# A change to a kernel

A Trainium2 kernel in raw Bass. Each change is traced through the code before it is run; then its result is given, and at the end why.

## The inputs

From the reference program:

~~~python
kernel_name = 'mk_adj_preln_d2_adj_r2_772926'
_drawn_inputs = setup_inputs
def setup_inputs(seed: int=0):
    np.random.seed(seed)
    _w = jnp.asarray
    def _rec_inputs():
        import jax
        import jax.numpy as jnp
        _gk = jax.random.key(seed)
        x = -0.0005207 + 1.001 * jax.random.normal(jax.random.fold_in(_gk, 1), (8192, 128), jnp.float32)
        _a = jax.random.bernoulli(jax.random.fold_in(_gk, 2), 0.000976562, (8192, 8192))
        _a = jnp.logical_or(_a, jnp.swapaxes(_a, -1, -2))
        _a = jnp.logical_or(_a, jnp.eye(8192, dtype=bool))
        _af = _a.astype(jnp.float32)
        adj = _af
        return (x, adj)
    x, adj = _rec_inputs()
    def _L0_gnn_setup():
        import jax, jax.numpy as jnp
        import numpy as np
        N = 4096
        IN_F = 128
        OUT_F = 128
        ATTN_DIM = 2
        NEG_INF = -1e+18
        key = jax.random.key(seed)
        k1, k2, k3, k4, k5 = jax.random.split(key, 5)
        node_feats = jax.random.normal(k1, (N, IN_F), dtype=jnp.float32)
        Ahat = (jax.random.uniform(k2, (N, N)) < 0.01).astype(jnp.float32)
        Ahat = Ahat.at[jnp.arange(N), jnp.arange(N)].set(1.0)
        bound_w = 1.0 / np.sqrt(IN_F)
        bound_wa = 1.0 / np.sqrt(OUT_F)
        bound_a = 1.0 / np.sqrt(2 * ATTN_DIM)
        w = jax.random.uniform(k3, (IN_F, OUT_F), minval=-bound_w, maxval=bound_w, dtype=jnp.float32)
        w_a = jax.random.uniform(k4, (OUT_F, ATTN_DIM), minval=-bound_wa, maxval=bound_wa, dtype=jnp.float32)
        a = jax.random.uniform(k5, (2 * ATTN_DIM, 1), minval=-bound_a, maxval=bound_a, dtype=jnp.float32)
        return {'node_feats': node_feats, 'Ahat': Ahat, 'w': w, 'w_a': w_a, 'a': a}
    _L0_gnn_all = _L0_gnn_setup()
    _L0_gnn_in = {k: v for k, v in _L0_gnn_all.items() if k in ('w', 'w_a', 'a')}
    del _L0_gnn_all
    def _L1_gnn_setup():
        import jax, jax.numpy as jnp
        import numpy as np
        N, F_IN, F_OUT = (4096, 128, 128)
        key = jax.random.key(seed)
        k1, k2, k3, k4 = jax.random.split(key, 4)
        X = jax.random.normal(k1, (N, F_IN), dtype=jnp.float32)
        A = jax.random.uniform(k2, (N, N), dtype=jnp.float32)
        W = jax.random.normal(k3, (F_OUT, F_IN), dtype=jnp.float32) * (1.0 / np.sqrt(F_IN))
        b = jax.random.normal(k4, (F_OUT,), dtype=jnp.float32) * 0.01
        return {'X': X, 'A': A, 'W': W, 'b': b}
    _L1_gnn_all = _L1_gnn_setup()
    _L1_gnn_in = {k: v for k, v in _L1_gnn_all.items() if k in ('W', 'b')}
    del _L1_gnn_all
    return {'x': x, 'adj': adj, 'L0_gnn_w': _L0_gnn_in['w'], 'L0_gnn_w_a': _L0_gnn_in['w_a'], 'L0_gnn_a': _L0_gnn_in['a'], 'L1_gnn_W': _L1_gnn_in['W'], 'L1_gnn_b': _L1_gnn_in['b']}
def setup_inputs(seed=0):
    import zlib
    import numpy as np
    out = dict(_drawn_inputs(seed))
    spreads = {}
    factors = {'L0_gnn_w_a': 8.0, 'L0_gnn_a': 8.0, 'L1_gnn_b': 6.058}
    for name, (base, spread) in spreads.items():
        noise = np.random.default_rng([zlib.crc32(name.encode()), seed]).standard_normal(out[name].shape)
        drawn = base * np.exp(spread * noise) if base else spread * noise
        out[name] = jnp.asarray(drawn.astype(out[name].dtype))
    for name, factor in factors.items():
        out[name] = (out[name] * factor).astype(out[name].dtype)
    return out
~~~

## The kernel

This version passes the check below. Parts that the changes do not touch are left out, as marked.

~~~python
from contextlib import ExitStack
import math
import numpy as np
import concourse.bass as bass
from concourse import mybir
F32, F16, BF16 = mybir.dt.float32, mybir.dt.float16, mybir.dt.bfloat16
U8, U16, U32, I32 = mybir.dt.uint8, mybir.dt.uint16, mybir.dt.uint32, mybir.dt.int32
ALU = mybir.AluOpType
ACT = mybir.ActivationFunctionType
AX = mybir.AxisListType
P = 128
N = 8192
D = 128
T = N // P
BL = 4
SB = T // BL
IW = BL * P
CT = 4
CH = T // CT
OCT = 8
NSTAGE = 4
NMASK = 4
ACT_MASKS = range(3, CH, 2)
EPS = 1e-5
# ... lines 25 to 27 left out
ROUND = float(3 << 22)
TOP = 60
BUCKETS = 3
LOW = TOP - 30 * BUCKETS + 1
M_SCALE = 1024.0
SPREAD = (30 * BUCKETS - 1) * math.log(2.0) - 1.5
NV0 = 2 * D + 2 + BUCKETS
BOUND = 2.0 ** 14 / (math.sqrt(D) * 1.42)
GROUPS = [(0, 1, 0), (1, 1, 0), (2, 1, 1), (3, 1, 1)] + [(2 * p, 2, p) for p in range(2, SB // 2)]
EARLY = [(e + 1) // 2 for e in range(SB - 1)] + [0]
FIRST_L1 = 1
ROW_STEPS = 5
PLACES = {0: [], 1: [13], 2: [-1, 13], 3: [-1, 7, 13], 4: [-1, 3, 7, 13], 5: [-1, 3, 7, 10, 13],
          6: [-1, 2, 4, 7, 10, 13], 7: [-1, 2, 4, 6, 8, 11, 13]}
ROW_PLACES = {
    "act": [dict(evac=0, low=1, sqrt=2, relu=3, store=4, turn=6, high=9),
            dict(evac=2, low=0, sqrt=4, relu=5, store=6, turn=8, high=12)],
    "dve": [dict(low=1, sums=1, stats=2, scales=3, v=9), dict(low=0, sums=2, stats=3, scales=4, v=11)],
    "pe": [dict(turn=5, weigh=7), dict(turn=5, weigh=7)],
}
LATE = 2
def row_parts(engine, octets, c):
    return [k for k, at in ROW_PLACES[engine][octets >= LATE].items() if at == c]
LATE_OCTETS = [(s, o) for s in range(SB) for o in range(EARLY[s], SB // 2)]
def row_order(engine):
    return sorted(ROW_PLACES[engine][0], key=ROW_PLACES[engine][0].get)
def act_masks_through(s, c):
    return len(ACT_MASKS) * s + sum(k <= c for k in ACT_MASKS)
def octets_before(s, first, octets):
    return sum(k // 2 for k in range(first)) + (s - first) * octets
def octets_through_late(s):
    return sum(EARLY) + sum(SB // 2 - o for o in EARLY[:s + 1])
def build(nc, ins, outs):
    adj, x_in, w_in, wT_in, waT_in, a_in, WT_in, b_in = ins
    out = outs
    att_dram = nc.dram_tensor("att_scratch", (P, SB, BL, D), F32, kind="Internal").ap()
    y_dram = nc.dram_tensor("y_scratch", (P, SB, BL, D), F32, kind="Internal").ap()
    ctx = ExitStack()
    def sb(name, shape, dt):
        return ctx.enter_context(nc.sbuf_tensor(name, shape, dt))
    def sem(name):
        return ctx.enter_context(nc.semaphore(name))
    bits = sb("bits", [P, SB, OCT * IW], U8)
    V0 = sb("V0", [P, T, NV0], F16)
    V1 = sb("V1", [P, T, 2 * D], F16)
# ... lines 73 to 75 left out
    unp = sb("unp", [P, 2, 2, OCT * IW // 2], F16)
# ... lines 77 to 79 left out
    yb = sb("yb", [P, BL, D], F32)
    low = sb("low", [P, BL, D], F32)
    ident = sb("ident", [P, P], F32)
    WT = sb("WT", [P, D], F32)
# ... lines 84 to 86 left out
    dall = sb("dall", [P, T], F32)
    sig = sb("sig", [P, 8], F32)
# ... lines 89 to 102 left out
    own = sb("own", [P, BL, D], F32)
    wide_f = sb("wide_f", [P, 1], I32)
    attg = sb("attg", [P, BL, D], F32)
# ... lines 106 to 108 left out
    H = low_half.rearrange("p (t f) -> p t f", f=D)
    X = high_half.rearrange("p (t f) -> p t f", f=D)
    v1f = V1[:, :, :].rearrange("p t f -> p (t f)").bitcast(F32)
    hT = [v1f[:, 512 * k:512 * k + 512] for k in range(2)]
    at = [1024]
    def small(n):
        a = at[0]
        at[0] += n
        return v1f[:, a:a + n]
# ... lines 118 to 154 left out
    ps0 = ctx.enter_context(nc.psum_tensor("ps0", [P, BL, 512], F32))
    ps1 = ctx.enter_context(nc.psum_tensor("ps1", [P, 2, 512], F32))
    psT = ctx.enter_context(nc.psum_tensor("psT", [P, 512], F32))
    psH = ctx.enter_context(nc.psum_tensor("psH", [P, 512], F32))
# ... lines 159 to 175 left out
    mean_cp = sem("mean_cp")
# ... lines 177 to 212 left out
    unpacked = sem("unpacked")
    l1_octet = sem("l1_octet")
# ... lines 215 to 229 left out
    v1_ready = sem("v1_ready")
    l1_low = sem("l1_low")
    l1_scaled = sem("l1_scaled")
    biased = sem("biased")
    own_ready = sem("own_ready")
    own_added = sem("own_added")
# ... lines 236 to 238 left out
    dall_done = sem("dall_done")
    l1_sum = sem("l1_sum")
    y_ready = sem("y_ready")
    y_stored = sem("y_stored")
    tail_x = [sem(f"tail_x{k}") for k in range(2)]
    tail_low = sem("tail_low")
    tail_sum = sem("tail_sum")
    tail_scaled = sem("tail_scaled")
    tail_out = sem("tail_out")
    out_stored = [sem(f"out_stored{k}") for k in range(2)]
    def wait(eng, s, value):
        if not isinstance(value, int) or value > 0:
            eng.wait_ge(s, value)
    def superblocks(eng, body):
        for first, count, octets in GROUPS:
            if count == 1:
                body(first, first, octets)
            else:
                with eng.Fori(first, first + count) as s:
                    body(s, first, octets)
    def wide(v):
        return v.unsqueeze(2).broadcast_to([P, v.shape[1], D])
    def per_block(v):
        return v.unsqueeze(1).broadcast_to([P, BL, D])
    def tail_ps(s):
        return ps0[:, 2 * (s % 2):2 * (s % 2) + 2, :]
    def tail_part(s):
        return ev[:, :, D * (s % 2):D * (s % 2) + D]
    def copy_products(copy, g):
        src = setH[g % 2][:, :, 0:2 * (D + 1)].rearrange("p a (b f) -> p a b f", b=2)
        copy(H[:, 4 * g:4 * g + 4, :].rearrange("p (a b) f -> p a b f", b=2), src[:, :, :, 0:D])
        copy(f[:, 4 * g:4 * g + 4].rearrange("p (a b) -> p a b", b=2), src[:, :, :, D]).then_inc(
            hp_cp if g < 8 else hp_cp2, 1)
# ... lines 272 to 275 left out
    def _(sp):
        for q in range(4):
            sp.dma_start(X[:, 16 * q:16 * q + 16, :],
                         x_in[:, 4 * q:4 * q + 4].rearrange("p s b f -> p (s b) f")).then_inc(x_part[q], 16)
            if q == 0:
                for dst, src in [(wG[:, 0:D], w_in), (wTt, wT_in), (waT[0:2, :], waT_in), (a2[0:2, :], a_in),
                                 (WT[:, :], WT_in), (bias[:, :], b_in)]:
                    sp.dma_start(dst, src).then_inc(weights_in, 16)
        for c in range(NSTAGE):
            sp.dma_start(stage[:, c, :], adj[0, c]).then_inc(adj_landed[c], 16)
        sp.wait_ge(wide_known, 1)
        wide_sp = sp.value_load(wide_f[0:1, 0:1], min_val=0, max_val=1)
        with sp.If(wide_sp > 0):
            with sp.Fori(0, SB) as s:
                for sweep in range(2):
                    with sp.Fori(0, CH) as c:
                        sp.wait_ge(g_free, 2 * CH * s + CH * sweep + c + 1)
                        sp.dma_start(g_adj, adj[s, c]).then_inc(g_landed, 16)
                sp.wait_ge(g_att, s + 1)
                sp.dma_start(att_dram[:, s], attg[:, :, :]).then_inc(g_stored, 16)
            sp.wait_ge(g_stored, 16 * SB + 1)
        def body(s, first, octets):
            for c in range(CH):
                n = CH * s + c
                if not (isinstance(s, int) and n < NSTAGE):
                    wait(sp, mask_ready, n - NSTAGE + 1)
                    wait(sp, byte_ready, n - NSTAGE + 1)
                    sp.dma_start(stage[:, c % NSTAGE, :], adj[s, c]).then_inc(adj_landed[c % NSTAGE], 16)
                if c == 13:
                    wait(sp, biased, s)
                    sp.dma_start(xb[:, :, :], x_in[:, s]).then_inc(x_loaded, 16)
                    with sp.If(wide_sp > 0):
                        wait(sp, att_used, s)
                        sp.dma_start(attg[:, :, :], att_dram[:, s]).then_inc(att_loaded, 16)
        superblocks(sp, body)
        for s in range(SB + 2):
            if s < SB:
                if s == 0:
                    sp.wait_ge(y_stored, 16 * SB)
                    sp.wait_ge(own_ready, SB)
                if s >= 2:
                    sp.wait_ge(out_stored[s % 2], 16 * (s // 2))
                sp.dma_start([xb, num][s % 2][:, :, :], y_dram[:, s]).then_inc(tail_x[s % 2], 16)
            if 1 <= s <= SB:
                sp.wait_ge(tail_out, s)
                sp.dma_start(out[:, s - 1], [xb, num][(s - 1) % 2][:, :, :]).then_inc(out_stored[(s - 1) % 2], 16)
        for k in range(2):
            sp.wait_ge(out_stored[k], 16 * SB // 2)
    @block.gpsimd
    def _(pool):
        nc.gpsimd.memset(ident[:], 0.0).then_inc(pool_consts, 1)
        nc.gpsimd.memset(one[:, :], 1.0)
        pool.wait_ge(pool_consts, 1)
        nc.gpsimd.affine_select(out=ident[:], in_=ident[:], compare_op=ALU.not_equal, fill=1.0, base=0,
                                pattern=[[-1, P]], channel_multiplier=1).then_inc(pool_consts, 1)
        for b in range(BUCKETS):
            nc.gpsimd.memset(cw[:, b:b + 1], 2.0 ** -(TOP - 14 - 30 * b)).then_inc(pool_consts, 1)
        for q in range(4):
            pool.wait_ge(var_done, q + 1)
            nc.gpsimd.tensor_tensor(X[:, 16 * q:16 * q + 16, :], X[:, 16 * q:16 * q + 16, :],
                                    mv[:, 16 * q:16 * q + 16, 0].unsqueeze(2).broadcast_to([P, 16, D]),
                                    ALU.subtract).then_inc(centred, 1)
        pool.wait_ge(kmax_done, 1)
        nc.gpsimd.partition_all_reduce(ext_all, ext, P, bass.bass_isa.ReduceOp.max).then_inc(kall_done, 1)
        for q in range(4):
            pool.wait_ge(v0_hi, q + 1)
            nc.gpsimd.tensor_tensor(V0[:, 16 * q:16 * q + 16, D:2 * D], X[:, 16 * q:16 * q + 16, :],
                                    V0[:, 16 * q:16 * q + 16, 0:D], ALU.subtract).then_inc(v0_lo, 1)
        def rows(s):
            e = s - 1
            if not (isinstance(s, int) and s - 2 < FIRST_L1):
                pool.wait_ge(l1_sum, s - 2)
                nc.gpsimd.tensor_tensor(low[:, :, :], low[:, :, :], wide(dback[:, :]), ALU.mult).then_inc(l1_scaled, 1)
                pool.wait_ge(l1_scaled, s - 2)
                pool.wait_ge(own_added, s - 1)
                nc.gpsimd.tensor_tensor(yb[:, :, :], yb[:, :, :], low[:, :, :], ALU.add).then_inc(y_ready, 1)
            pool.wait_ge(z_ready, e + 1)
            if isinstance(s, int):
                pool.wait_ge(mean_cp, 1)
            nc.gpsimd.tensor_tensor(ev[:, :, 0:D], wide(zero_row[:, :]), per_block(meanh[:, :]),
                                    ALU.mult).then_inc(zrow_done, 1)
            with pool.If(wide_pool > 0):
                pool.wait_ge(att_loaded, 16 * (e + 1))
                pool.wait_ge(row_step, ROW_STEPS * (e + 1))
                nc.gpsimd.tensor_tensor(num[:, :, :], attg[:, :, :],
                                        one[:, :].unsqueeze(2).broadcast_to([P, BL, D]), ALU.mult).then_inc(att_used, 1)
                pool.wait_ge(att_used, e + 1)
            pool.wait_ge(x_loaded, 16 * (e + 1))
            pool.wait_ge(zrow_done, e + 1)
            nc.gpsimd.tensor_tensor(xb[:, :, :], xb[:, :, :], ev[:, :, 0:D], ALU.add).then_inc(xz_ready, 1)
            pool.wait_ge(h_ready, e + 1)
            wait(pool, y_stored, 16 * e)
            nc.gpsimd.tensor_tensor(yb[:, :, :], xb[:, :, :], per_block(bias[:, :]), ALU.add).then_inc(biased, 1)
            pool.wait_ge(v1_hi, e + 1)
            nc.gpsimd.tensor_tensor(V1s[:, e, :, D:2 * D], num[:, :, :], V1s[:, e, :, 0:D],
                                    ALU.subtract).then_inc(v1_ready, 1)
            nc.gpsimd.tensor_tensor(own[:, :, :], num[:, :, :], wide(dself[:, :]), ALU.mult).then_inc(own_ready, 1)
            pool.wait_ge(own_ready, e + 1)
            pool.wait_ge(biased, e + 1)
            nc.gpsimd.tensor_tensor(yb[:, :, :], yb[:, :, :], own[:, :, :], ALU.add).then_inc(own_added, 1)
        pool.wait_ge(wide_known, 1)
        wide_pool = pool.value_load(wide_f[0:1, 0:1], min_val=0, max_val=1)
        rows(1)
        rows(2)
        with pool.Fori(3, SB + 1) as s:
            rows(s)
    @block.scalar
    def _(act):
        act.wait_ge(vec_consts, 2)
        for g in range(16):
            act.wait_ge(tr_done, g + 1)
# ... lines 387 to 398 left out
        def high_parts(q):
            sl = slice(16 * q, 16 * q + 16)
            act.wait_ge(v0_f32, q + 1)
            nc.scalar.activation(V0[:, sl, 0:D], X[:, sl, :], ACT.Copy).then_inc(v0_hi, 1)
        high_parts(0)
        act.wait_ge(wide_known, 1)
# ... lines 405 to 408 left out
        def rows(s, part, before):
            e = s - 1
            if part == "evac":
                act.wait_ge(l0_done, CH * (e + 1))
                wait(act, rowW_done, e)
                nc.scalar.activation(ev[:, :, :], ps0[:, :, 0:NV0], ACT.Copy).then_inc(ev_ready, 1)
            if part == "low" and not (isinstance(s, int) and s - 2 < FIRST_L1):
                act.wait_ge(l1_octet, before)
                wait(act, y_ready, s - 3)
                nc.scalar.activation(low[:, :, :].rearrange("p (a b) f -> p a b f", b=2),
                                     ps1[:, :, :].rearrange("p a (b f) -> p a b f", b=2)[:, :, :, D:2 * D],
                                     ACT.Copy).then_inc(l1_low, 1)
            if part == "sqrt":
                act.wait_ge(sq_ready, e + 1)
                nc.scalar.activation(rs[:, :], sq[:, :], ACT.Sqrt).then_inc(sqrt_done, 1)
            if part == "relu":
                act.wait_ge(rs_ready, e + 1)
                for b in range(BL):
                    last = nc.scalar.activation(num[:, b, :], xb[:, b, :], ACT.Relu, bias=nbias[:, b:b + 1],
                                                scale=rs[:, b:b + 1])
                last.then_inc(h_ready, 1)
            if part == "store" and not (isinstance(s, int) and s < 2):
                if isinstance(s, int) and s == 2:
                    act.wait_ge(own_added, 1)
                else:
                    act.wait_ge(y_ready, s - 2)
                act.dma_start(y_dram[:, s - 2], yb[:, :, :]).then_inc(y_stored, 16)
            if part == "turn":
                act.wait_ge(rowT_done, e + 1)
                nc.scalar.activation(ev[:, :, 0:D], psT[:, :].rearrange("p (b f) -> p b f", b=BL),
                                     ACT.Copy).then_inc(rowT_copied, 1)
            if part == "high":
                act.wait_ge(v_ready, e + 1)
                nc.scalar.activation(V1s[:, e, :, 0:D], num[:, :, :], ACT.Copy).then_inc(v1_hi, 1)
        def body(s, first, octets):
            for c in range(CH):
                n = CH * s + c
                act.wait_ge(adj_landed[c % NSTAGE], 4 * 16 * s + 16 * (c // NSTAGE + 1))
                if c in ACT_MASKS:
                    wait(act, l0_done, n - NMASK + 1)
                    k = CT * c + CT - 1
                    if isinstance(s, int) and s == 0 and c == ACT_MASKS[0]:
                        act.wait_ge(scale_known, 1)
                    nc.scalar.activation(mask[:, c % NMASK, (CT - 1) * IW:CT * IW],
                                         stage[:, c % NSTAGE, (CT - 1) * IW:CT * IW], ACT.Relu,
                                         scale=scale2[:, k:k + 1]).then_inc(act_mask_ready, 1)
                if c < 2:
                    if isinstance(s, int) and s == 0 and c == 0:
                        act.wait_ge(mean_mm, 1)
                        act.wait_ge(v0_f32, 1)
                    dst = bits[:, s, c * CT * IW:(c + 1) * CT * IW]
                else:
                    wait(act, packed, 14 * s + (c - 2) - 1)
                    dst = byte[:, c % 2, :]
                nc.scalar.activation(dst.rearrange("p (a l r) -> p a r l", l=P, r=2),
                                     stage[:, c % NSTAGE, :].rearrange("p (a r l) -> p a r l", l=P, r=2),
                                     ACT.Copy).then_inc(byte_ready, 1)
                if isinstance(s, int) and s == 0 and c in (3, 4, 6):
                    high_parts({3: 1, 4: 2, 6: 3}[c])
                if not (isinstance(s, int) and s == 0):
                    for part in row_parts("act", octets, c):
                        rows(s, part, octets_before(s, first, octets))
        superblocks(act, body)
        for part in row_order("act"):
            rows(SB, part, sum(EARLY))
        act.wait_ge(own_added, SB)
        act.dma_start(y_dram[:, SB - 1], yb[:, :, :]).then_inc(y_stored, 16)
        for s in range(SB):
            act.wait_ge(l1_octet, octets_through_late(s))
            if s >= 2:
                act.wait_ge(tail_out, s - 1)
            nc.scalar.activation(tail_part(s).rearrange("p (a b) f -> p a b f", b=2),
                                 tail_ps(s).rearrange("p a (b f) -> p a b f", b=2)[:, :, :, D:2 * D],
                                 ACT.Copy).then_inc(tail_low, 1)
    @block.tensor
    def _(pe):
        pe.wait_ge(weights_in, 96)
        nc.tensor.matmul(ps1[:, 0, 0:1], waT[0:2, :], a2[0:2, :], start=True, stop=True).then_inc(w_mm, 1)
        pe.wait_ge(g_cp, 1)
        nc.tensor.matmul(ps1[:, 0, 1:2], wTt, wa2, start=True, stop=True).then_inc(w_mm, 1)
        pe.wait_ge(wsq_done, 2)
        pe.wait_ge(vec_consts, 2)
        nc.tensor.matmul(ps1[:, 1, 0:2 * D], ones, wsq, start=True, stop=True).then_inc(w_mm, 1)
        pe.wait_ge(pool_consts, 2)
        pe.wait_ge(g_cp, 2)
# ... lines 494 to 527 left out
                def tile(k, begin, end):
                    pe.wait_ge(g_ready, T * s + k + 1)
                    for b in range(BL):
                        last = nc.tensor.matmul(ps0[:, b, 0:D + 1], g_prob[:, b * P:(b + 1) * P], g_h,
                                                start=begin, stop=end)
                    last.then_inc(g_mm, 1)
# ... lines 534 to 538 left out
        def chunk(s, c):
            n = CH * s + c
            pe.wait_ge(mask_ready, n + 1)
            for t in range(CT):
                k = CT * c + t
                if c in ACT_MASKS and t == CT - 1:
                    pe.wait_ge(act_mask_ready, act_masks_through(s, c))
                for b in range(BL):
                    last = nc.tensor.matmul(ps0[:, b, 0:NV0], mask[:, c % NMASK, t * IW + b * P:t * IW + (b + 1) * P],
                                            V0[:, k, :], start=(k == 0), stop=(k == T - 1))
            last.then_inc(l0_done, 1)
        def octet(sums, count, o, slot, begin, end):
            pe.wait_ge(unpacked, count + 1)
            for t in range(OCT):
                for b in range(BL):
                    last = nc.tensor.matmul(sums[:, b // 2, (b % 2) * 2 * D:(b % 2 + 1) * 2 * D],
                                            unp[:, slot, b % 2, t * 256 + (b // 2) * P:t * 256 + (b // 2 + 1) * P],
                                            V1[:, OCT * o + t, :], start=(begin and t == 0 and b % 2 == 0),
                                            stop=(end and t == OCT - 1), skip_group_check=True)
            return last
        def rows(s, part):
            e = s - 1
            if part == "turn":
                pe.wait_ge(h_ready, e + 1)
                for b in range(BL):
                    last = nc.tensor.transpose(psT[:, b * P:(b + 1) * P], num[:, b, :], ident[:, :])
                last.then_inc(rowT_done, 1)
            if part == "weigh":
                pe.wait_ge(rowT_copied, e + 1)
                wait(pe, v_ready, e)
                for b in range(BL):
                    last = nc.tensor.matmul(psH[:, b * P:(b + 1) * P], ev[:, b, 0:D], WT[:, :],
                                            start=(b == 0), stop=(b == BL - 1), skip_group_check=True)
                last.then_inc(rowW_done, 1)
        def body(s, first, octets):
            for c in range(CH):
                if c == 0:
                    take(s, first, octets, -1)
                    if isinstance(s, int) and s == 0:
                        pe.wait_ge(v0_lo, 1)
                    else:
                        pe.wait_ge(ev_ready, s)
                if isinstance(s, int) and s == 0 and c % 4 == 0 and c:
                    pe.wait_ge(v0_lo, c // 4 + 1)
                chunk(s, c)
                if not (isinstance(s, int) and s == 0):
                    for part in row_parts("pe", octets, c):
                        rows(s, part)
                take(s, first, octets, c)
        def take(s, first, octets, c):
            for o, at in enumerate(PLACES[octets]):
                if at == c:
                    if isinstance(s, int) and s - 2 < FIRST_L1:
                        pe.wait_ge(mean_cp, 1)
                    elif o == 0:
                        pe.wait_ge(l1_sum, s - 2)
                    pe.wait_ge(v1_ready, 2 * o + 2)
                    octet(ps1, octets_before(s, first, octets) + o, o, o % 2, o == 0, o == octets - 1).then_inc(l1_octet, 1)
        superblocks(pe, body)
        for count, (s, o) in enumerate(LATE_OCTETS, sum(EARLY)):
            if o == EARLY[s]:
                wait(pe, tail_sum, s - 1)
                if s == 0:
                    pe.wait_ge(ev_ready, SB)
            if (s, o) == (0, SB // 2 - 1):
                pe.wait_ge(v1_ready, SB)
            octet(tail_ps(s), count, o, count % 2, o == EARLY[s], o == SB // 2 - 1).then_inc(l1_octet, 1)
            for part in {(0, 3): ["turn"], (0, 5): ["weigh"]}.get((s, o), ()):
                rows(SB, part)
    def own_maxima(dve):
        steps = 3 * T + 6
        f_of = f.rearrange("p (c t) -> p c t", t=CT)
        fs_of = fs.rearrange("p (c t) -> p c t", t=CT)
        rstd_of = rstd.rearrange("p (c t) -> p c t", t=CT)
        H_of = H.rearrange("p (c t) f -> p c t f", t=CT)
        def step(ins, n):
            ins.then_inc(g_vec, 1)
            dve.wait_ge(g_vec, n)
        step(nc.vector.tensor_scalar(nf1, ext_all[:, 1:2], 1.0, None, ALU.add), 1)
        nc.vector.tensor_scalar(fs, f, nf1, 0.5, ALU.add, ALU.max).then_inc(g_vec, 1)
        nc.vector.memset(g_max, 0.0).then_inc(g_vec, 1)
        nc.vector.memset(g_h[:, D:D + 1], 1.0).then_inc(g_free, 1)
# ... lines 621 to 671 left out
    def _(dve):
        steps = [0]
        def link(ins):
            steps[0] += 1
            ins.then_inc(vec_step, 1)
            dve.wait_ge(vec_step, steps[0])
        nc.vector.memset(ones, 1.0).then_inc(vec_consts, 1)
        nc.vector.memset(epsc, EPS).then_inc(vec_consts, 1)
        def stats(q):
            dve.wait_ge(x_part[q], 16)
            for t in range(16 * q, 16 * q + 16):
                last = nc.vector.bn_stats(st[:, t, :], X[:, t, :])
            link(last)
            for t in range(16 * q, 16 * q + 16):
                last = nc.vector.bn_aggr(mv[:, t, :], st[:, t, :])
            last.then_inc(var_done, 1)
# ... lines 688 to 728 left out
        def scaled_products(q):
            sl = slice(16 * q, 16 * q + 16)
            nc.vector.tensor_tensor(X[:, sl, :], H[:, sl, :], wide(mS[:, sl]), ALU.mult).then_inc(v0_f32, 1)
# ... lines 732 to 759 left out
        def pack(s, c):
            if c < 2:
                return
            dve.wait_ge(byte_ready, CH * s + c + 1)
            if c >= 4:
                dve.wait_ge(packed, 14 * s + (c - 2) - 1)
            dst = bits[:, s, (c % 2) * CT * IW:(c % 2 + 1) * CT * IW].bitcast(U32)
            nc.vector.scalar_tensor_tensor(dst, byte[:, c % 2, :].bitcast(U32), c // 2, dst,
                                           ALU.logical_shift_left, ALU.bitwise_or).then_inc(packed, 1)
        def unpack(s, o, slot, free):
            wait(dve, l1_octet, free)
            for par in range(2):
                shift = 14 - o - 8 * par
                last = nc.vector.tensor_scalar(
                    unp[:, slot, par, :].bitcast(U32), bits[:, s, :].bitcast(U32), abs(shift), 0x40004000,
                    ALU.logical_shift_left if shift >= 0 else ALU.logical_shift_right, ALU.bitwise_and)
            last.then_inc(unpacked, 1)
        def rows(s, part):
            e = s - 1
            def step(ins, k):
                ins.then_inc(row_step, 1)
                dve.wait_ge(row_step, ROW_STEPS * e + k)
            if part == "sums":
                dve.wait_ge(ev_ready, e + 1)
                wait(dve, own_ready, e)
                nc.vector.tensor_tensor(cprod[:, :, :], ev[:, :, 2 * D + 2:NV0],
                                        cw[:, :].unsqueeze(1).broadcast_to([P, BL, BUCKETS]), ALU.mult)
                step(nc.vector.tensor_tensor(den[:, :], ev[:, :, 2 * D], ev[:, :, 2 * D + 1], ALU.add), 1)
                step(nc.vector.tensor_reduce(cnt[:, :], cprod[:, :, :], AX.X, ALU.add), 2)
                nc.vector.tensor_tensor(num[:, :, :], ev[:, :, 0:D], ev[:, :, D:2 * D], ALU.add)
                step(nc.vector.tensor_scalar(zero_row[:, :], cnt[:, :], 0.0, None, ALU.is_equal), 3)
                nc.vector.scalar_tensor_tensor(den[:, :], den[:, :], sig[:, 2:3], zero_row[:, :], ALU.mult,
                                               ALU.add).then_inc(z_ready, 1)
                dve.wait_ge(z_ready, e + 1)
                step(nc.vector.reciprocal(rden[:, :], den[:, :]), 4)
                step(nc.vector.tensor_tensor(num[:, :, :], num[:, :, :], wide(rden[:, :]), ALU.mult), 5)
            if part == "stats":
                dve.wait_ge(xz_ready, e + 1)
                nc.vector.scalar_tensor_tensor(xb[:, :, :], num[:, :, :], 0.0, xb[:, :, :], ALU.max,
                                               ALU.add).then_inc(x1_ready, 1)
                dve.wait_ge(x1_ready, e + 1)
                for b in range(BL):
                    last = nc.vector.bn_stats(bst[:, b, :], xb[:, b, :])
                last.then_inc(rstat_done, 1)
                dve.wait_ge(rstat_done, 2 * e + 1)
                nc.vector.tensor_scalar(sq[:, BL:2 * BL], cnt[:, :], 1.0, None, ALU.add)
                for b in range(BL):
                    last = nc.vector.bn_aggr(bmv[:, b, :], bst[:, b, :])
                last.then_inc(rstat_done, 1)
                dve.wait_ge(rstat_done, 2 * e + 2)
                nc.vector.tensor_scalar(sq[:, 0:BL], bmv[:, :, 1], EPS, None, ALU.add).then_inc(sq_ready, 1)
            if part == "scales":
                if not (isinstance(s, int) and s - 2 < FIRST_L1):
                    dve.wait_ge(y_ready, s - 2)
                dve.wait_ge(sqrt_done, e + 1)
                nc.vector.reciprocal(rs[:, :], rs[:, :]).then_inc(rs_recip, 1)
                dve.wait_ge(rs_recip, e + 1)
                nc.vector.scalar_tensor_tensor(nbias[:, :], bmv[:, :, 0], -1.0, rs[:, 0:BL], ALU.mult, ALU.mult)
                nc.vector.tensor_copy(dalls[:, e, :], rs[:, BL:2 * BL])
                nc.vector.tensor_scalar(dsig[:, :], rs[:, BL:2 * BL], sig[:, 1:2], None, ALU.mult)
                nc.vector.tensor_scalar(dself[:, :], rs[:, BL:2 * BL], sig[:, 3:4], None, ALU.mult)
                nc.vector.tensor_scalar(dback[:, :], rs[:, BL:2 * BL], sig[:, 4:5], None,
                                        ALU.mult).then_inc(rs_ready, 1)
            if part == "low" and not (isinstance(s, int) and s - 2 < FIRST_L1):
                dve.wait_ge(l1_low, s - 2)
                part4 = low[:, :, :].rearrange("p (a b) f -> p a b f", b=2)
                nc.vector.tensor_tensor(part4, ps1[:, :, :].rearrange("p a (b f) -> p a b f", b=2)[:, :, :, 0:D],
                                        part4, ALU.add).then_inc(l1_sum, 1)
            if part == "v":
                dve.wait_ge(rowW_done, e + 1)
                dve.wait_ge(rs_ready, e + 1)
                nc.vector.tensor_tensor(num[:, :, :], psH[:, :].rearrange("p (b f) -> p b f", b=BL),
                                        wide(dsig[:, :]), ALU.mult).then_inc(v_ready, 1)
        def body(s, first, octets):
            place = {}
            for o, at in enumerate(PLACES[octets]):
                place[at + 1 if at in place else at] = o
            def take(c):
                if c in place:
                    o = place[c]
                    if o == 0:
                        dve.wait_ge(packed, 14 * s)
                    unpack(s - 1, o, o % 2, octets_before(s, first, octets) + (o - 1 if o >= 2 else 0))
            take(-1)
            for c in range(CH):
                n = CH * s + c
                dve.wait_ge(adj_landed[c % NSTAGE], 4 * 16 * s + 16 * (c // NSTAGE + 1))
                wait(dve, l0_done, n - NMASK + 1)
                for t in range(CT - (c in ACT_MASKS)):
                    k = CT * c + t
                    last = nc.vector.tensor_scalar(mask[:, c % NMASK, t * IW:(t + 1) * IW],
                                                   stage[:, c % NSTAGE, t * IW:(t + 1) * IW], 0.0,
                                                   scale2[:, k:k + 1], ALU.is_gt, ALU.mult)
                last.then_inc(mask_ready, 1)
                if isinstance(s, int) and s == 0:
                    if c == 2:
                        count_columns()
                    if c in (2, 3, 6):
                        scaled_products({2: 1, 3: 2, 6: 3}[c])
                    if c == 3:
                        dve.wait_ge(mean_mm, 2)
                        nc.vector.tensor_scalar(meanh[:, :], ps1[:, 0, 128:256], 1.0 / N, 0.0, ALU.mult,
                                                ALU.max).then_inc(mean_cp, 1)
                pack(s, c)
                if not (isinstance(s, int) and s == 0):
                    for part in row_parts("dve", octets, c):
                        rows(s, part)
                take(c)
        superblocks(dve, body)
        def finish(s):
            ybuf = [xb, num][s % 2]
            part = tail_part(s)
            part4 = part.rearrange("p (a b) f -> p a b f", b=2)
            dve.wait_ge(tail_low, s + 1)
            nc.vector.tensor_tensor(part4, tail_ps(s).rearrange("p a (b f) -> p a b f", b=2)[:, :, :, 0:D], part4,
                                    ALU.add).then_inc(tail_sum, 1)
            dve.wait_ge(tail_sum, s + 1)
            dve.wait_ge(dall_done, 1)
            nc.vector.tensor_tensor(part, part, wide(dalls[:, s, :]), ALU.mult).then_inc(tail_scaled, 1)
            dve.wait_ge(tail_scaled, s + 1)
            dve.wait_ge(tail_x[s % 2], 16 * (s // 2 + 1))
            nc.vector.tensor_tensor(ybuf[:, :, :], ybuf[:, :, :], part, ALU.add).then_inc(tail_out, 1)
        dve.wait_ge(packed, 14 * SB)
        for count, (s, o) in enumerate(LATE_OCTETS, sum(EARLY)):
            unpack(s, o, count % 2, max(sum(EARLY), count - 1))
            if s == 0:
                for part in {1: ["low", "sums"], 2: ["stats"], 3: ["scales"], 6: ["v"]}.get(o, ()):
                    rows(SB, part)
            if count > sum(EARLY):
                before, first = LATE_OCTETS[count - sum(EARLY) - 1]
                if before >= 1 and first == EARLY[before]:
                    if before == 1:
                        nc.vector.tensor_scalar(dall[:, :], dall[:, :], sig[:, 4:5], None,
                                                ALU.mult).then_inc(dall_done, 1)
                    finish(before - 1)
        finish(SB - 1)
    ctx.close()
_INS = [("adj", (SB, CH, P, CT * IW)), ("x", (P, SB, BL, D)), ("w", (D, D)), ("wT", (D, D)), ("waT", (2, D)),
        ("a", (2, 1)), ("WT", (D, D)), ("b", (P, D))]
def kernel(x, adj, L0_gnn_w, L0_gnn_w_a, L0_gnn_a, L1_gnn_W, L1_gnn_b):
    import concourse.bacc as bacc
# ... lines 901 to 914 left out
    ins = [nc.dram_tensor(f"{name}_in", shape, F32, kind="ExternalInput").ap() for name, shape in _INS]
    out = nc.dram_tensor("out", (P, SB, BL, D), F32, kind="ExternalOutput").ap()
# ... lines 917 to 921 left out
~~~

## The check

Each version is built for the chip and then run in the instruction-level simulator with its race detector on. The run must end, and the outputs must be finite and agree with the reference within bounds. A version can fail by a data race, a semaphore race, a deadlock, NaN or inf, wrong values, a read of memory that it has not written, or a refusal by the build. The simulator fills memory that was never written with NaN and refuses most reads of bytes that still belong to an earlier tile.

## Change 1, to the kernel above

~~~diff
--- before.py
+++ after.py
@@ -33,12 +33,25 @@
 SPREAD = (30 * BUCKETS - 1) * math.log(2.0) - 1.5
 NV0 = 2 * D + 2 + BUCKETS
 BOUND = 2.0 ** 14 / (math.sqrt(D) * 1.42)
-GROUPS = [(0, 1, 0), (1, 1, 0), (2, 1, 1), (3, 1, 1)] + [(2 * p, 2, p) for p in range(2, SB // 2)]
-EARLY = [(e + 1) // 2 for e in range(SB - 1)] + [0]
-FIRST_L1 = 1
+FIRST_L1 = 2
+GROUPS = [(0, 1, 0), (1, 1, 0), (2, 1, 0), (3, 1, 1)] + [(2 * p, 2, p) for p in range(2, SB // 2)]
+PLACES = {0: [], 1: [13], 2: [-1, 13], 3: [-1, 6, 13], 4: [-1, 3, 7, 13], 5: [-1, 3, 7, 10, 13],
+          6: [-1, 2, 4, 7, 10, 13], 7: [-1, 2, 4, 6, 8, 11, 13]}
+BACKLOG = {3: (6, [(8, 0), (10, 1)]), 4: (5, [(10, 2)])}
+BACKLOG_ROWS = [0, 1, 3, 4]
+FIRST_BACKLOG = 6
 ROW_STEPS = 5
-PLACES = {0: [], 1: [13], 2: [-1, 13], 3: [-1, 7, 13], 4: [-1, 3, 7, 13], 5: [-1, 3, 7, 10, 13],
-          6: [-1, 2, 4, 7, 10, 13], 7: [-1, 2, 4, 6, 8, 11, 13]}
+def sequence(octets):
+    back, extra = BACKLOG.get(octets, (0, []))
+    return sorted([(at, 0, o) for o, at in enumerate(PLACES[octets])] + [(at, back, o) for at, o in extra])
+def taken_by(e):
+    taken = []
+    for first, count, octets in GROUPS:
+        for s in range(first, first + count):
+            for _, back, o in sequence(octets):
+                if (s - back if back else s - 1) == e:
+                    taken.append(o)
+    return taken
 ROW_PLACES = {
     "act": [dict(evac=0, low=1, sqrt=2, relu=3, store=4, turn=6, high=9),
             dict(evac=2, low=0, sqrt=4, relu=5, store=6, turn=8, high=12)],
@@ -48,20 +61,26 @@
 LATE = 2
 def row_parts(engine, octets, c):
     return [k for k, at in ROW_PLACES[engine][octets >= LATE].items() if at == c]
-LATE_OCTETS = [(s, o) for s in range(SB) for o in range(EARLY[s], SB // 2)]
+LATE_OF = [[o for o in range(SB // 2) if o not in taken_by(s)] for s in range(SB)]
+LATE_OCTETS = [(s, o) for s in range(SB) for o in LATE_OF[s]]
+EARLY_OCTETS = SB * SB // 2 - len(LATE_OCTETS)
 def row_order(engine):
     return sorted(ROW_PLACES[engine][0], key=ROW_PLACES[engine][0].get)
 def act_masks_through(s, c):
     return len(ACT_MASKS) * s + sum(k <= c for k in ACT_MASKS)
 def octets_before(s, first, octets):
-    return sum(k // 2 for k in range(first)) + (s - first) * octets
+    before = sum(count * len(sequence(k)) for start, count, k in GROUPS if start < first)
+    return before + (s - first) * len(sequence(octets))
+def shares(s):
+    return s - 1 - FIRST_L1
 def octets_through_late(s):
-    return sum(EARLY) + sum(SB // 2 - o for o in EARLY[:s + 1])
+    return EARLY_OCTETS + sum(len(o) for o in LATE_OF[:s + 1])
 def build(nc, ins, outs):
     adj, x_in, w_in, wT_in, waT_in, a_in, WT_in, b_in = ins
     out = outs
     att_dram = nc.dram_tensor("att_scratch", (P, SB, BL, D), F32, kind="Internal").ap()
     y_dram = nc.dram_tensor("y_scratch", (P, SB, BL, D), F32, kind="Internal").ap()
+    backlog_dram = nc.dram_tensor("backlog_scratch", (P, len(BACKLOG_ROWS), BL, D), F32, kind="Internal").ap()
     ctx = ExitStack()
     def sb(name, shape, dt):
         return ctx.enter_context(nc.sbuf_tensor(name, shape, dt))
@@ -242,6 +261,10 @@
     y_stored = sem("y_stored")
     tail_x = [sem(f"tail_x{k}") for k in range(2)]
     tail_low = sem("tail_low")
+    backlog_copied = sem("backlog_copied")
+    backlog_stored = sem("backlog_stored")
+    backlog_loaded = sem("backlog_loaded")
+    backlog_added = sem("backlog_added")
     tail_sum = sem("tail_sum")
     tail_scaled = sem("tail_scaled")
     tail_out = sem("tail_out")
@@ -262,6 +285,7 @@
         return v.unsqueeze(1).broadcast_to([P, BL, D])
     def tail_ps(s):
         return ps0[:, 2 * (s % 2):2 * (s % 2) + 2, :]
+    backlog_buffers = [low, yb, own, attg]
     def tail_part(s):
         return ev[:, :, D * (s % 2):D * (s % 2) + D]
     def copy_products(copy, g):
@@ -309,6 +333,9 @@
                         sp.dma_start(attg[:, :, :], att_dram[:, s]).then_inc(att_loaded, 16)
         superblocks(sp, body)
         for s in range(SB + 2):
+            if s == 1:
+                for k, buffer in enumerate(backlog_buffers):
+                    sp.dma_start(buffer[:, :, :], backlog_dram[:, k]).then_inc(backlog_loaded, 16)
             if s < SB:
                 if s == 0:
                     sp.wait_ge(y_stored, 16 * SB)
@@ -344,9 +371,9 @@
         def rows(s):
             e = s - 1
             if not (isinstance(s, int) and s - 2 < FIRST_L1):
-                pool.wait_ge(l1_sum, s - 2)
+                pool.wait_ge(l1_sum, shares(s))
                 nc.gpsimd.tensor_tensor(low[:, :, :], low[:, :, :], wide(dback[:, :]), ALU.mult).then_inc(l1_scaled, 1)
-                pool.wait_ge(l1_scaled, s - 2)
+                pool.wait_ge(l1_scaled, shares(s))
                 pool.wait_ge(own_added, s - 1)
                 nc.gpsimd.tensor_tensor(yb[:, :, :], yb[:, :, :], low[:, :, :], ALU.add).then_inc(y_ready, 1)
             pool.wait_ge(z_ready, e + 1)
@@ -377,7 +404,8 @@
         wide_pool = pool.value_load(wide_f[0:1, 0:1], min_val=0, max_val=1)
         rows(1)
         rows(2)
-        with pool.Fori(3, SB + 1) as s:
+        rows(3)
+        with pool.Fori(4, SB + 1) as s:
             rows(s)
     @block.scalar
     def _(act):
@@ -414,7 +442,7 @@
                 nc.scalar.activation(ev[:, :, :], ps0[:, :, 0:NV0], ACT.Copy).then_inc(ev_ready, 1)
             if part == "low" and not (isinstance(s, int) and s - 2 < FIRST_L1):
                 act.wait_ge(l1_octet, before)
-                wait(act, y_ready, s - 3)
+                wait(act, y_ready, shares(s) - 1)
                 nc.scalar.activation(low[:, :, :].rearrange("p (a b) f -> p a b f", b=2),
                                      ps1[:, :, :].rearrange("p a (b f) -> p a b f", b=2)[:, :, :, D:2 * D],
                                      ACT.Copy).then_inc(l1_low, 1)
@@ -428,10 +456,10 @@
                                                 scale=rs[:, b:b + 1])
                 last.then_inc(h_ready, 1)
             if part == "store" and not (isinstance(s, int) and s < 2):
-                if isinstance(s, int) and s == 2:
-                    act.wait_ge(own_added, 1)
+                if isinstance(s, int) and s - 2 < FIRST_L1:
+                    act.wait_ge(own_added, s - 1)
                 else:
-                    act.wait_ge(y_ready, s - 2)
+                    act.wait_ge(y_ready, shares(s))
                 act.dma_start(y_dram[:, s - 2], yb[:, :, :]).then_inc(y_stored, 16)
             if part == "turn":
                 act.wait_ge(rowT_done, e + 1)
@@ -440,9 +468,18 @@
             if part == "high":
                 act.wait_ge(v_ready, e + 1)
                 nc.scalar.activation(V1s[:, e, :, 0:D], num[:, :, :], ACT.Copy).then_inc(v1_hi, 1)
+        def backlog(s, taken):
+            act.wait_ge(l1_octet, taken)
+            act.wait_ge(y_ready, shares(s))
+            nc.scalar.activation(low[:, :, :], psT[:, :].rearrange("p (b f) -> p b f", b=BL),
+                                 ACT.Copy).then_inc(backlog_copied, 1)
+            act.wait_ge(backlog_copied, s - FIRST_BACKLOG + 1)
+            act.dma_start(backlog_dram[:, s - FIRST_BACKLOG], low[:, :, :]).then_inc(backlog_stored, 16)
         def body(s, first, octets):
             for c in range(CH):
                 n = CH * s + c
+                if octets in BACKLOG and c == 15:
+                    act.wait_ge(backlog_stored, 16 * (s - FIRST_BACKLOG + 1))
                 act.wait_ge(adj_landed[c % NSTAGE], 4 * 16 * s + 16 * (c // NSTAGE + 1))
                 if c in ACT_MASKS:
                     wait(act, l0_done, n - NMASK + 1)
@@ -468,9 +505,11 @@
                 if not (isinstance(s, int) and s == 0):
                     for part in row_parts("act", octets, c):
                         rows(s, part, octets_before(s, first, octets))
+                if octets in BACKLOG and c == 13:
+                    backlog(s, octets_before(s, first, octets) + len(sequence(octets)) - 1)
         superblocks(act, body)
         for part in row_order("act"):
-            rows(SB, part, sum(EARLY))
+            rows(SB, part, EARLY_OCTETS)
         act.wait_ge(own_added, SB)
         act.dma_start(y_dram[:, SB - 1], yb[:, :, :]).then_inc(y_stored, 16)
         for s in range(SB):
@@ -556,6 +595,17 @@
                                             V1[:, OCT * o + t, :], start=(begin and t == 0 and b % 2 == 0),
                                             stop=(end and t == OCT - 1), skip_group_check=True)
             return last
+        def backlog_octet(count, o, slot, begin, end):
+            pe.wait_ge(unpacked, count + 1)
+            for t in range(OCT):
+                for b in range(BL):
+                    for part in range(2):
+                        last = nc.tensor.matmul(psT[:, b * P:(b + 1) * P],
+                                                unp[:, slot, b % 2, t * 256 + (b // 2) * P:t * 256 + (b // 2 + 1) * P],
+                                                V1[:, OCT * o + t, part * D:(part + 1) * D],
+                                                start=(begin and t == 0 and b == 0 and part == 0),
+                                                stop=(end and t == OCT - 1), skip_group_check=True)
+            return last
         def rows(s, part):
             e = s - 1
             if part == "turn":
@@ -586,23 +636,30 @@
                         rows(s, part)
                 take(s, first, octets, c)
         def take(s, first, octets, c):
-            for o, at in enumerate(PLACES[octets]):
-                if at == c:
-                    if isinstance(s, int) and s - 2 < FIRST_L1:
-                        pe.wait_ge(mean_cp, 1)
-                    elif o == 0:
-                        pe.wait_ge(l1_sum, s - 2)
-                    pe.wait_ge(v1_ready, 2 * o + 2)
-                    octet(ps1, octets_before(s, first, octets) + o, o, o % 2, o == 0, o == octets - 1).then_inc(l1_octet, 1)
+            before = octets_before(s, first, octets)
+            for q, (at, back, o) in enumerate(sequence(octets)):
+                if at != c:
+                    continue
+                pe.wait_ge(v1_ready, 2 * o + 2)
+                if back:
+                    last = backlog_octet(before + q, o, q % 2, o == BACKLOG[octets][1][0][1],
+                                         o == BACKLOG[octets][1][-1][1])
+                    last.then_inc(l1_octet, 1)
+                    continue
+                if isinstance(s, int) and s - 2 < FIRST_L1:
+                    pe.wait_ge(mean_cp, 1)
+                elif o == 0:
+                    pe.wait_ge(l1_sum, shares(s))
+                octet(ps1, before + q, o, q % 2, o == 0, o == octets - 1).then_inc(l1_octet, 1)
         superblocks(pe, body)
-        for count, (s, o) in enumerate(LATE_OCTETS, sum(EARLY)):
-            if o == EARLY[s]:
+        for count, (s, o) in enumerate(LATE_OCTETS, EARLY_OCTETS):
+            if o == LATE_OF[s][0]:
                 wait(pe, tail_sum, s - 1)
                 if s == 0:
                     pe.wait_ge(ev_ready, SB)
             if (s, o) == (0, SB // 2 - 1):
                 pe.wait_ge(v1_ready, SB)
-            octet(tail_ps(s), count, o, count % 2, o == EARLY[s], o == SB // 2 - 1).then_inc(l1_octet, 1)
+            octet(tail_ps(s), count, o, count % 2, o == LATE_OF[s][0], o == LATE_OF[s][-1]).then_inc(l1_octet, 1)
             for part in {(0, 3): ["turn"], (0, 5): ["weigh"]}.get((s, o), ()):
                 rows(SB, part)
     def own_maxima(dve):
@@ -810,7 +867,7 @@
                 nc.vector.tensor_scalar(sq[:, 0:BL], bmv[:, :, 1], EPS, None, ALU.add).then_inc(sq_ready, 1)
             if part == "scales":
                 if not (isinstance(s, int) and s - 2 < FIRST_L1):
-                    dve.wait_ge(y_ready, s - 2)
+                    dve.wait_ge(y_ready, shares(s))
                 dve.wait_ge(sqrt_done, e + 1)
                 nc.vector.reciprocal(rs[:, :], rs[:, :]).then_inc(rs_recip, 1)
                 dve.wait_ge(rs_recip, e + 1)
@@ -821,7 +878,7 @@
                 nc.vector.tensor_scalar(dback[:, :], rs[:, BL:2 * BL], sig[:, 4:5], None,
                                         ALU.mult).then_inc(rs_ready, 1)
             if part == "low" and not (isinstance(s, int) and s - 2 < FIRST_L1):
-                dve.wait_ge(l1_low, s - 2)
+                dve.wait_ge(l1_low, shares(s))
                 part4 = low[:, :, :].rearrange("p (a b) f -> p a b f", b=2)
                 nc.vector.tensor_tensor(part4, ps1[:, :, :].rearrange("p a (b f) -> p a b f", b=2)[:, :, :, 0:D],
                                         part4, ALU.add).then_inc(l1_sum, 1)
@@ -831,15 +888,14 @@
                 nc.vector.tensor_tensor(num[:, :, :], psH[:, :].rearrange("p (b f) -> p b f", b=BL),
                                         wide(dsig[:, :]), ALU.mult).then_inc(v_ready, 1)
         def body(s, first, octets):
-            place = {}
-            for o, at in enumerate(PLACES[octets]):
-                place[at + 1 if at in place else at] = o
+            place = {at: q for q, (at, _, _) in enumerate(sequence(octets))}
             def take(c):
                 if c in place:
-                    o = place[c]
-                    if o == 0:
+                    q = place[c]
+                    _, back, o = sequence(octets)[q]
+                    if q == 0:
                         dve.wait_ge(packed, 14 * s)
-                    unpack(s - 1, o, o % 2, octets_before(s, first, octets) + (o - 1 if o >= 2 else 0))
+                    unpack(s - (back or 1), o, q % 2, octets_before(s, first, octets) + max(q - 1, 0))
             take(-1)
             for c in range(CH):
                 n = CH * s + c
@@ -874,20 +930,26 @@
             nc.vector.tensor_tensor(part4, tail_ps(s).rearrange("p a (b f) -> p a b f", b=2)[:, :, :, 0:D], part4,
                                     ALU.add).then_inc(tail_sum, 1)
             dve.wait_ge(tail_sum, s + 1)
+            if s in BACKLOG_ROWS:
+                k = BACKLOG_ROWS.index(s)
+                if k == 0:
+                    dve.wait_ge(backlog_loaded, 16 * len(BACKLOG_ROWS))
+                nc.vector.tensor_tensor(part, part, backlog_buffers[k][:, :, :], ALU.add).then_inc(backlog_added, 1)
+                dve.wait_ge(backlog_added, k + 1)
             dve.wait_ge(dall_done, 1)
             nc.vector.tensor_tensor(part, part, wide(dalls[:, s, :]), ALU.mult).then_inc(tail_scaled, 1)
             dve.wait_ge(tail_scaled, s + 1)
             dve.wait_ge(tail_x[s % 2], 16 * (s // 2 + 1))
             nc.vector.tensor_tensor(ybuf[:, :, :], ybuf[:, :, :], part, ALU.add).then_inc(tail_out, 1)
         dve.wait_ge(packed, 14 * SB)
-        for count, (s, o) in enumerate(LATE_OCTETS, sum(EARLY)):
-            unpack(s, o, count % 2, max(sum(EARLY), count - 1))
+        for count, (s, o) in enumerate(LATE_OCTETS, EARLY_OCTETS):
+            unpack(s, o, count % 2, max(EARLY_OCTETS, count - 1))
             if s == 0:
                 for part in {1: ["low", "sums"], 2: ["stats"], 3: ["scales"], 6: ["v"]}.get(o, ()):
                     rows(SB, part)
-            if count > sum(EARLY):
-                before, first = LATE_OCTETS[count - sum(EARLY) - 1]
-                if before >= 1 and first == EARLY[before]:
+            if count > EARLY_OCTETS:
+                before, first = LATE_OCTETS[count - EARLY_OCTETS - 1]
+                if before >= 1 and first == LATE_OF[before][0]:
                     if before == 1:
                         nc.vector.tensor_scalar(dall[:, :], dall[:, :], sig[:, 4:5], None,
                                                 ALU.mult).then_inc(dall_done, 1)
~~~

### Trace

1. The diff in order.
- Constants: `FIRST_L1` becomes 2, the third group has 0 octets, and `PLACES[3]` is `[-1, 6, 13]`. `BACKLOG`, `sequence` and `taken_by` are new.
- `EARLY` gives way to `LATE_OF` and `EARLY_OCTETS`. `octets_before` and `octets_through_late` are recounted, and `shares(s)` = s-3 is new.
- New DRAM `backlog_scratch` and four new `backlog_*` semaphores. `backlog_buffers` reuses `low`, `yb`, `own`, `attg`.
- SP: four loads at tail s == 1.
- Pool: `l1_sum` and `l1_scaled` targets use `shares`. `rows(3)` is unrolled.
- ACT: new `backlog` part at c 13 (psT to `low` to DRAM), a wait at c 15, new `y_ready` targets.
- PE: `backlog_octet` into psT. `take` walks `sequence`. The tail walks `LATE_OF`.
- DVE: `take` walks `sequence`, `finish` adds the backlog, and the tail loop uses the new constants around an unchanged dictionary of row parts.

2. Counts by hand. Sequence lengths by octets are 0:0, 1:1, 2:2, 3:5, 4:5, 5:5, 6:6, 7:7. Early octets are 1 (s=3) + 4 + 10 + 10 + 10 + 12 + 14 = 61. `LATE_OF` sizes for rows 0..15 are 6, 6, 7, 5, 5, 5, 5, 4, 4, 3, 3, 2, 2, 1, 1, 8, which sum to 67. 61 + 67 = 128 = SB*SB/2, so `EARLY_OCTETS` agrees. `octets_before(6)` = 1 + 4 = 5.

3. Slots of `unp`. For s=6 the sequence is (-1,0,0), (6,0,1), (8,6,0), (10,6,1), (13,0,2), with slots 0,1,0,1,0. Could DVE overwrite a slot still being read? q=2 waits `l1_octet` >= 5+1, meaning octet q=0 is finished. At s=7, q=0 reuses slot 0 and waits for all 10 earlier octets. q=1 waits for 10 too, which covers the previous slot 1. PE waits `unpacked` >= count+1. The slots hold.

4. psT sharing. PE transposes at c=5, `weigh` at c=7 waits `rowT_copied`, and only then does the c=8 backlog octet write psT. ACT's read at c=13 waits `l1_octet` >= before+4, which includes q=3, the c=10 octet. That is the last backlog octet for both s=6 and s=8. The following transpose waits `h_ready` of the next row. ACT raises it after its own `act.wait_ge(backlog_copied, ...)`, so the read is over. The start flag is set once, at b=0 part=0. The Trainium skill's PSUM page says it clears the bits of the whole bank in the written quadrants, so the other columns overwrite first and then add. psT is one 512-column fp32 bank. Values are sound.

5. `low` in the backlog. At s=6 ACT waits `y_ready` >= 3. Pool rows 4, 5 and 6 each give one, so Pool's last read of `low` is done. The DMA reads `low`, and c=15 waits `backlog_stored` >= 16 before the next superblock's "low" write. The four stores (s=6..9) each target one of four indices.

6. `FIRST_L1` = 2. Stores at s=2 and s=3 wait `own_added` >= 1 and 2. The first share is for s=4: PE's octet at s=3 waits `mean_cp`, ACT "low" waits before=1, DVE waits `l1_low` >= 1, and Pool waits `l1_sum` >= 1. `dback` at that time is row 2's, written by `rows(3)`. Its rewrite at s=4 waits `y_ready` >= 1. Consistent.

7. Readiness of V1. Backlog octet 2 at s=8 waits `v1_ready` >= 6, with rows 0..5 long done. At s=6, octet 2 at c=13 needs row 5, whose ACT "high" part is at c=12. The ACT backlog at c=13 needs only the octet at c=10, so no cycle arises there.

8. Tail loads. SP at s=1 has passed `y_stored` >= 256 and `own_ready` >= 16. The last y store waits `own_added` >= 16, and Pool's reads of `low`, `yb` and `own` precede that. `finish(0)` waits `backlog_loaded` >= 64, the total of all four loads.

9. DVE tail. It runs `for count, (s, o) in enumerate(LATE_OCTETS, EARLY_OCTETS)` and, for s == 0, the parts of `{1: ["low", "sums"], 2: ["stats"], 3: ["scales"], 6: ["v"]}`. Does row 0 still have a late o == 1? In `taken_by(0)`, direct entries need s=1, whose sequence is empty. Backlog entries with back=6 at s=6 give s-back = 0 and append o = 0 and 1. So `LATE_OF[0]` = [2,3,4,5,6,7], and the first pair is (0, 2). Key 1 is never looked up with s == 0, so `rows(SB, "low")` and `rows(SB, "sums")` are never emitted on DVE. Before the change row 0 kept all eight octets, and o == 1 existed.

10. Follow the absence. `l1_sum` is incremented only in DVE "low", which now runs for s = 4..15: 12 increments. Pool's last trip, s=16, begins with `pool.wait_ge(l1_sum, shares(s))`, with shares(16) = 13. It never passes. Even beyond it, `z_ready` >= 16 has no producer, since "sums" for row 15 is missing.
DVE, after unpacking (0, 2), emits "stats", whose first instruction waits `xz_ready` >= 16. That comes only from Pool's `rows(16)`. ACT finishes "evac" and "low" for SB, then waits `sq_ready` >= 16, which DVE gives only inside "stats". PE does octet (0, 2), then waits `unpacked` for (0, 3), which DVE never reaches. SP waits `y_stored` >= 256, behind ACT. All five streams stop.

11. The PE-side hooks `(0, 3)` and `(0, 5)` still match members of `LATE_OF[0]`, so only DVE's key 1 is lost. The left-out lines of `count_columns`, `own_maxima` and `kernel` do not bear on these semaphores as printed.

12. Weighing. The slot reuse, psT sharing, `low` reuse and `shares` targets all close. The missing DVE parts for the last row stop the machine on every schedule, with `l1_sum` at 12 against 13 and `xz_ready` at 15 against 16. Nothing earlier in the main loop was found to fault. The forecast is a hang in the tail.

Verdict before the run: it deadlocks (chance of passing: 2 in 100).

### Result

The version deadlocked.

~~~text
DeadlockException: Deadlock detected!
simulate(): machine quiescent with 58 timeline(s) still parked — deadlock:
  core 0 I-13319: parked on SemWait { wait: SyncWait { sync_type: semaphore, id: 164, ant_name: Some("xz_ready"), wait_mode: sem_ge_imm, wait_value: Some(16), wait_reg: None }, receive_overhead_ns: 7 }
  core 0 I-1333: parked on SemWait { wait: SyncWait { sync_type: semaphore, id: 187, ant_name: Some("y_stored"), wait_mode: sem_ge_imm, wait_value: Some(256), wait_reg: None }, receive_overhead_ns: 0 }
  core 0 I-1517: parked on SemWait { wait: SyncWait { sync_type: semaphore, id: 185, ant_name: Some("l1_sum"), wait_mode: sem_ge_reg, wait_value: None, wait_reg: Some("Pool_tmp_1514") }, receive_overhead_ns: 35 }
[cut]
~~~

## Trying a fix

Steps 9 and 10 found this fault. The parked waits `xz_ready` >= 16, `y_stored` >= 256 and Pool's register wait on `l1_sum` (target 13) all trace to `rows(SB, "low")` and `rows(SB, "sums")`, hung on key 1, which `LATE_OF[0]` lacks. The message is cut.

~~~diff
--- before.py
+++ after.py
@@ -946,5 +946,5 @@
             unpack(s, o, count % 2, max(EARLY_OCTETS, count - 1))
             if s == 0:
-                for part in {1: ["low", "sums"], 2: ["stats"], 3: ["scales"], 6: ["v"]}.get(o, ()):
+                for part in {2: ["low", "sums"], 3: ["stats"], 4: ["scales"], 6: ["v"]}.get(o, ()):
                     rows(SB, part)
             if count > EARLY_OCTETS:
~~~

All five parts are emitted again, in order. The new risk is a cycle with PE: `scales` follows the unpack of (0, 4), which needs only `l1_octet` >= 62, reached before PE's "turn". Likewise `v` follows the unpack of (0, 6), which needs 64, reached before "weigh". Neither closes a loop. The tail with its backlog loads and `finish` has not run yet, so a race or wrong value hidden there remains the main doubt; a pass is likely. Chance of passing: 86 in 100.

The patched version passed the check.

The run confirms that every stream now ends and the values agree, so the patch cures the fault; it was not run on a chip. It brings back the two lost parts, with the waits and increments they hold, and keeps the backlog. PE's `(0, 3)` and `(0, 5)` hooks stay on octet numbers, so "turn" has two late octets ahead of it where the original kernel had four. Both hooks would be lost likewise if row 0 gave up those octets.

## Why change 1 failed

A wait whose increments the program does not contain never passes, whatever the schedule; the rule comes from the code and the message. Before the change these lines were protected by `EARLY[0]` = 0: row 0 kept all eight late octets, so each key of the dictionary had a member to match. A chip would hang too.

The trace in hindsight. The forecast was right. Step 9 decided it by computing `LATE_OF[0]`, and step 10 carried it to the waits that the message shows parked. The recount agrees: 61 early plus 67 late octets make 128, and `z_ready` stops at 15.

The failing run did not settle the tail half of the backlog path. The patched version keeps the psT sharing, the reuse of `low` and the four tail loads, so the simulator accepts them there. The finding did not rest on left-out lines.

To carry over. When a change shortens or filters a list that a loop walks, check every dictionary or comparison keyed by the old members, on each engine, and count the emitted increments against the last waits.
